# A change to a kernel

A Trainium2 kernel in raw Bass. Each change is traced through the code before it is run; then its result is given, and at the end why.

## The inputs

The reference program's inputs, by name, type and shape:

~~~text
x: float32 [16, 128, 256]
ctx_2048: float32 [16, 128, 256]
L0_xattn_Wh: float32 [2, 128, 128]
L0_xattn_wg_w: float32 [256, 256]
L0_xattn_wo_w: float32 [256, 256]
L0_xattn_gn_gamma: float32 [256]
L0_xattn_gn_beta: float32 [256]
L0_ffn_gate_w: float32 [8, 256]
L0_ffn_w_gate: float32 [8, 256, 176]
L0_ffn_w_up: float32 [8, 256, 176]
L0_ffn_w_down: float32 [8, 176, 256]
L0_ffn_shgate_w: float32 [256]
L0_ffn_shw_gate: float32 [256, 352]
L0_ffn_shw_up: float32 [256, 352]
L0_ffn_shw_down: float32 [352, 256]
L1_xattn_theta_w: float32 [64, 128]
L1_xattn_theta_b: float32 [64]
L1_xattn_phi_w: float32 [64, 128]
L1_xattn_phi_b: float32 [64]
L1_xattn_g_w: float32 [64, 128]
L1_xattn_g_b: float32 [64]
L1_xattn_ln_gamma: float32 [64, 256]
L1_xattn_ln_beta: float32 [64, 256]
L1_xattn_out_w: float32 [128, 64]
L1_xattn_out_b: float32 [128]
L1_ffn_w_gate: float32 [1024, 256]
L1_ffn_w_up: float32 [1024, 256]
L1_ffn_w_down: float32 [256, 1024]
~~~

## The kernel

This version passes the check below. Parts that the changes do not touch are left out, as marked.

~~~python
from contextlib import ExitStack
import concourse.bass as bass
from concourse import mybir
ALU = mybir.AluOpType
ACT = mybir.ActivationFunctionType
AX = mybir.AxisListType
F32 = mybir.dt.float32
F32R = mybir.dt.float32r
BF16 = mybir.dt.bfloat16
P = 128
NB = 16
D = 256
DC = D // P
HEADS, HD = 2, 128
NE, HE, HS = 8, 176, 352
HID = NE * HE + HS
NCH = -(-HID // P)
CH = [min(P, HID - P * j) for j in range(NCH)]
NROUTE = NE + 1
GT = 4
NG = NB // GT
GN = GT * P
# ... lines 23 to 52 left out
    def sb(self, name, shape, dt=F32, stack=None):
        return (stack or self.stack).enter_context(self.nc.sbuf_tensor(name, shape, dt))
# ... lines 55 to 76 left out
def norm_stats(dve, n, src, t, u, base=0):
    dve.bn_stats(n.stats[:, u], src).then_inc(n.stats_done[u], 1)
def stats_landed(dve, n, t, u, base=0):
    if not isinstance(t, int):
        dve.wait_ge(n.stats_done[u], t + base + 1)
def norm_aggr(dve, n, t, u, eps, base=0):
    if isinstance(t, int):
        dve.wait_ge(n.stats_done[u], t + base + 1)
    dve.bn_aggr(n.mv[:, u], n.stats[:, u]).then_inc(n.mv_done[u], 1)
    dve.wait_ge(n.mv_done[u], t + base + 1)
    dve.wait_ge(n.rstd_done[u], t + base)
    dve.tensor_scalar(n.ve[:, u:u + 1], n.mv[:, u, 1:2], eps, None, ALU.add).then_inc(n.ve_done[u], 1)
def norm_rstd(pool, n, half, t, u, base=0):
    pool.wait_ge(n.ve_done[u], t + base + 1)
    pool.tensor_tensor(n.rstd[:, u:u + 1], n.ve[:, u:u + 1], half[:, u:u + 1], ALU.pow).then_inc(n.rstd_done[u], 1)
def normalise(dve, n, out, src, t, u, base=0):
    dve.wait_ge(n.rstd_done[u], t + base + 1)
    dve.tensor_scalar(out, src, n.mv[:, u, 0:1], n.rstd[:, u:u + 1], ALU.subtract, ALU.mult).then_inc(n.h_done[u], 1)
def program(nc, a, out, upto="all"):
    with ExitStack() as stack:
        whole = Core(nc, stack)
        bank = [stack.enter_context(nc.psum_tensor(f"bank{i}", [P, 512], F32)) for i in range(8)]
        x = whole.sb("x", [P, NB, D])
        ident = whole.sb("ident", [P, P])
        identb = whole.sb("identb", [P, P], BF16)
        half = whole.sb("half", [P, 2])
        kept = whole.sb("kept", [P, NB, D])
        late_w = whole.sb("late_w", [P, 3, IC * D])
        wabs_part = whole.sb("wabs_part", [P, NG, 3])
        late_in = whole.sem("late_in")
        late = (kept, late_w, wabs_part, late_in)
        with ExitStack() as part:
            first_layers(nc, a, Core(nc, part), bank, x, ident, identb, half, late)
        if upto == "B":
            with nc.Block() as block:
                @block.sync
                def _(sp):
                    done = nc.alloc_semaphore(name="done")
                    sp.dma_start(out["x2"], x[:]).then_inc(done, 16)
                    sp.wait_ge(done, 16)
            return
        with ExitStack() as part:
            last_layers(nc, a, out, Core(nc, part), bank, x, ident, half, late)
def first_layers(nc, a, core, bank, x, ident, identb, half, late):
    sb, sem, sem2 = core.sb, core.sem, core.sem2
    h = sb("h", [P, 2, D])
    ln, gn = Norm(core, "ln"), Norm(core, "gn")
    s1 = ExitStack()
    v, late_w, wabs_part, late_in = late
    w = late_w[:, 0:2].rearrange("p i (b d) -> p (i b) d", b=NB // 2)
    w_raw = late_w[:, 2, 0:2 * WSTEP].rearrange("p (u n) -> p u n", u=2)
    ctxT = late_w[:, 2, 2 * WSTEP:2 * WSTEP + 2 * D].rearrange("p (u h s) -> p u h s", u=2, h=HEADS)
    s2 = ExitStack()
    w_hi = sb("w_hi", [P, WPACK], F32R, s2)
    w_lo = sb("w_lo", [P, WPACK], F32R, s2)
    h2_hi = sb("h2_hi", [P, NB, DC, P], F32R, s2)
# ... lines 133 to 139 stand in the diff
    wh = sb("wh", [P, HEADS, HD], F32, s3)
    whT = sb("whT", [P, HEADS, HD], F32, s3)
    whwh = sb("whwh", [P, HEADS, HD], F32, s3)
    wg = sb("wg", [P, DC, D], F32, s3)
    wo = sb("wo", [P, DC, D], F32, s3)
    decayT = sb("decayT", [P, HEADS, P], F32, s3)
    attT = sb("attT", [P, HEADS, P], F32, s3)
    gamma = sb("gamma", [P, D], F32, s3)
    beta = sb("beta", [P, D], F32, s3)
    nmr = sb("nmr", [P, 2], F32, s3)
    router = sb("router", [P, DC, P], F32, s3)
    router_hi = sb("router_hi", [P, DC, P], F32R, s3)
    router_lo = sb("router_lo", [P, DC, P], F32R, s3)
    y = sb("y", [P, 2, D], F32, s3)
    prod = sb("prod", [P, 2, D], F32, s3)
    prodT = sb("prodT", [P, 2, DC, P], F32, s3)
    s3.close()
    s5 = ExitStack()
    silu_g = sb("silu_g", [P, 2, GN], F32, s5)
    act_f = sb("act_f", [P, 2, GN], F32, s5)
    act_hi = sb("act_hi", [P, 2, GN], F32R, s5)
    act_lo = sb("act_lo", [P, 2, GN], F32R, s5)
    gate3 = sb("gate3", [P, NB, 3 * NROUTE], BF16, s5)
    s5.close()
    lgT = v[0:NROUTE, :, 0:P]
    lg = v[:, :, P:P + NROUTE]
# ... lines 166 to 172 stand in the diff
    middle = w[:, :, P + 48:P + 49]
    s2.close()
    s1.close()
    consts_in = sem("consts_in")
    cast_in = sem("cast_in")
    x_in = sem2("x_in")
    ctxT_in = sem2("ctxT_in")
    wraw_in = sem2("wraw_in")
    exponents = sem("exponents")
    wh_ready = sem("wh_ready")
    whwh_done = sem("whwh_done")
    hT_done = sem2("hT_done")
    hT_copied = sem2("hT_copied")
    v_done = sem2("v_done")
    v_copied = sem2("v_copied")
    r_done = sem2("r_done")
    r_copied = sem2("r_copied")
    w_done = sem2("w_done")
    w_copied = sem2("w_copied")
    scored = sem2("scored")
    whi_done = sem2("whi_done")
    wlo_done = sem2("wlo_done")
    att_masked = sem("att_masked")
    att_done = sem("att_done")
    router_split = sem("router_split")
    o_done = sem2("o_done")
    nmr_done = sem2("nmr_done")
    y_done = sem2("y_done")
    yg_done = sem2("yg_done")
    yb_done = sem2("yb_done")
    prod_done = sem2("prod_done")
    prodT_done = sem2("prodT_done")
    prodT_copied = sem2("prodT_copied")
    delta_done = sem2("delta_done")
    x1_done = sem2("x1_done")
    h2T_done = sem2("h2T_done")
    h2hi_done = sem2("h2hi_done")
    h2lo_done = sem2("h2lo_done")
    logitsT_done = sem("logitsT_done")
    logitsT_copied = sem("logitsT_copied")
    logits_done = sem("logits_done")
    routing = sem("routing")
    tanh_done = sem("tanh_done")
    gate3_done = sem("gate3_done")
    gatesT_done = sem("gatesT_done")
    gatesT_copied = sem("gatesT_copied")
    g_done = sem2("g_done")
    u_done = sem2("u_done")
    spread_done = sem2("spread_done")
    silu_done = sem2("silu_done")
    su_done = sem2("su_done")
    act_done = sem2("act_done")
    acthi_done = sem2("acthi_done")
    actlo_done = sem2("actlo_done")
    down_done = sem2("down_done")
    x2_done = sem("x2_done")
    psT, psV, psR, psW = [bank[0], bank[1]], bank[2], bank[3], bank[4]
    psS = [bank[5], bank[6]]
    psO, psPT, psD, psHT = [bank[0], bank[1]], bank[2], bank[3], [bank[4], bank[7]]
    psG, psU, psC, psY = bank[0:2], bank[2:4], bank[4:6], bank[6:8]
    def tokens(ap, g, c):
# ... lines 234 to 245 stand in the diff
            sp.dma_start(entry(x[:], t, u), a["x"].rearrange("(t u) p d -> t u p d", u=2)[bass.ds(t, 1), u].rearrange("o p d -> p (o d)")).then_inc(x_in[u], 16)
        def load_ctxT(t, u):
            sp.wait_ge(ctxT_in[u], 16 * t)
            sp.wait_ge(scored[u], t)
            sp.dma_start(ctxT[:, u], a["ctxT"].rearrange("p (t u) h s -> p t u h s", u=2)[:, bass.ds(t, 1), u].rearrange("p o h s -> p (o h) s")).then_inc(ctxT_in[u], 16)
        steps(sp, NB, [(0, load_x), (2, load_ctxT)])
        for u in range(2):
            sp.wait_ge(wlo_done[u], NB // 2)
        sp.wait_ge(gatesT_copied, 2)
        sp.dma_start(v[:], a["ctx"].rearrange("b p d -> p b d")).then_inc(late_in, 16)
        for i, src in enumerate(("qgate", "qup", "qdown")):
# ... lines 257 to 263 stand in the diff
            dve.wait_ge(x_in[u], 16 * (t + 1))
            dve.wait_ge(ln.h_done[u], t)
            norm_stats(dve, ln, entry(x[:], t, u), t, u)
        def s_aggr(t, u):
            norm_aggr(dve, ln, t, u, LN_EPS)
        def s_h(t, u):
            stats_landed(dve, ln, t + u, 1 - u)
            dve.wait_ge(hT_done[u], t)
            normalise(dve, ln, h[:, u], entry(x[:], t, u), t, u)
        def s_w(t, u):
            dve.wait_ge(w_done[u], t + 1)
            dve.tensor_scalar(entry(w[:], t, u), psW[:, 0:D], 0.0, None, ALU.max).then_inc(w_copied[u], 1)
        steps(dve, NB, [(3, s_w), (0, s_stats), (1, s_h), (0, s_aggr)])
        for u in range(2):
            dve.wait_ge(scored[u], NB // 2)
        for k in range(HEADS):
            dve.tensor_tensor(attT[:, k], psS[k][:, 0:P], decayT[:, k], ALU.mult).then_inc(att_masked, 1)
        dve.wait_ge(att_masked, HEADS)
        dve.scalar_tensor_tensor(out=attT[:], in0=attT[:], scalar=-1.0, in1=attT[:], op0=ALU.mult, op1=ALU.max).then_inc(att_masked, 1)
        dve.wait_ge(att_masked, HEADS + 1)
        dve.tensor_scalar(attT[:], attT[:], 1.0, None, ALU.max).then_inc(att_done, 1)
        def s_h2(t, u):
            dve.wait_ge(h2T_done[u], t)
            if not isinstance(t, int):
                dve.wait_ge(x1_done[u], t + 2)
            normalise(dve, ln, h[:, u], entry(x[:], t, u), t, u, NB // 2)
        def s_prod(t, u):
            stats_landed(dve, ln, t - 1, u, NB // 2)
            dve.wait_ge(yb_done[u], t + 1)
            dve.wait_ge(prodT_done[u], t)
            dve.tensor_tensor(prod[:, u], y[:, u], entry(w[:], t, u), ALU.mult).then_inc(prod_done[u], 1)
        def s_x1(t, u):
            dve.wait_ge(delta_done[u], t + 1)
            dve.tensor_tensor(entry(x[:], t, u), psD[:, 0:D], entry(x[:], t, u), ALU.add).then_inc(x1_done[u], 1)
        def s_stats2(t, u):
            if isinstance(t, int):
                dve.wait_ge(x1_done[u], t + 1)
            norm_stats(dve, ln, entry(x[:], t, u), t, u, NB // 2)
        def s_lo(t, u):
            dve.wait_ge(h2hi_done[u], t + 1)
            dve.tensor_tensor(entry(h2_lo[:], t, u), two(psHT[u]), entry(h2_hi[:], t, u).bitcast(F32),
                              ALU.subtract).then_inc(h2lo_done[u], 1)
        def s_aggr2(t, u):
            norm_aggr(dve, ln, t, u, LN_EPS, NB // 2)
        def s_gstats(t, u):
            dve.wait_ge(o_done[u], t + 1)
            norm_stats(dve, gn, psO[u][:, 0:D], t, u)
        def s_nmr(t, u):
            stats_landed(dve, gn, t + u, 1 - u)
            dve.wait_ge(gn.rstd_done[u], t + 1)
            dve.wait_ge(y_done[u], t)
            dve.scalar_tensor_tensor(out=nmr[:, u:u + 1], in0=gn.mv[:, u, 0:1], scalar=-1.0, in1=gn.rstd[:, u:u + 1],
                                     op0=ALU.mult, op1=ALU.mult).then_inc(nmr_done[u], 1)
        def s_gaggr(t, u):
            norm_aggr(dve, gn, t, u, GN_EPS)
        steps(dve, NB, [(0, s_gstats), (1, s_nmr), (0, s_gaggr), (4, s_x1), (6, s_h2), (4, s_stats2), (2, s_prod), (4, s_aggr2), (7, s_lo)])
        step = [0]
        def then(op):
# ... lines 322 to 337 stand in the diff
        then(dve.tensor_reduce(middle, mine, AX.X, ALU.add))
        then(dve.tensor_tensor(gate[:, :, 0:NE], lg[:, :, 0:NE], middle.to_broadcast([P, NB, NE]), ALU.subtract))
        then(dve.tensor_scalar(gate[:, :, NE:NROUTE], lg[:, :, NE:NROUTE], 0.5, None, ALU.mult))
        dve.wait_ge(tanh_done, 1)
        then(dve.scalar_tensor_tensor(out=gate, in0=gate, scalar=1.0, in1=chosen, op0=ALU.add, op1=ALU.mult))
        for q in range(3):
            part = gate3[:, :, q * NROUTE:(q + 1) * NROUTE]
            then(dve.tensor_copy(part, gate if q == 0 else rest))
            if q < 2:
                then(dve.tensor_tensor(rest, gate if q == 0 else rest, part, ALU.subtract))
# ... lines 348 to 354 stand in the diff
        dve.sem_inc(x2_done, 1)
        def weigh(g, j):
            u, n, m = j % 2, 7 * g + j // 2, CH[j]
            dve.wait_ge(silu_done[u], n + 2)
            dve.wait_ge(u_done[u], n + 1)
            dve.wait_ge(acthi_done[u], n + 1)
            dve.wait_ge(actlo_done[u], n + 1)
            dve.tensor_tensor(act_f[0:m, u], silu_g[0:m, u], psU[u][0:m, :], ALU.mult).then_inc(su_done[u], 1)
            dve.wait_ge(su_done[u], n + 2)
            dve.wait_ge(spread_done[u], n + 1)
            dve.tensor_tensor(act_f[0:m, u], act_f[0:m, u], psC[u][0:m, :], ALU.mult).then_inc(act_done[u], 1)
        def add_down(g):
            dve.wait_ge(down_done[0], 7 * g + 8)
            dve.wait_ge(down_done[1], 7 * g + 8)
            for k in range(2):
                xs = x[:].rearrange("p (g i) d -> p g i d", g=NG)[:, bass.ds(g, 1), 2 * k:2 * k + 2].rearrange("p o i d -> p (o i d)")
                dve.tensor_tensor(xs, psY[k][:, :], xs, ALU.add).then_inc(x2_done, 1)
        def group(g):
            for j in range(2, NCH):
                weigh(g, j)
            dve.wait_ge(late_in, 4 * 16)
            dve.tensor_reduce(wabs_part[:, bass.ds(g, 1)].rearrange("p o i -> p (o i)"),
                              late_w[:].rearrange("p i (g n) -> p g i n", g=NG)[:, bass.ds(g, 1)].rearrange("p o i n -> p (o i) n"),
                              AX.X, ALU.add, apply_absolute_value=True)
        weigh(0, 0)
        weigh(0, 1)
        with dve.Fori(0, NG - 1) as g:
            group(g)
            weigh(g + 1, 0)
            weigh(g + 1, 1)
            add_down(g)
        group(NG - 1)
        add_down(NG - 1)
    @block.gpsimd
    def _(pool):
        pool.dma_start(identb[:], a["ident"]).then_inc(cast_in, 16)
        pool.dma_start(spread[:], a["spread"]).then_inc(cast_in, 16)
        pool.memset(half[:], -0.5).then_inc(exponents, 1)
        pool.wait_ge(exponents, 1)
        def s_rstd(t, u):
            norm_rstd(pool, ln, half, t, u)
        def s_wlo(t, u):
            pool.wait_ge(whi_done[u], t + 1)
            pool.tensor_tensor(entry(w_lo[:].rearrange("p (b n) -> p b n", b=NB), t, u), w_raw[:, u],
                               entry(w_hi[:].rearrange("p (b n) -> p b n", b=NB), t, u).bitcast(F32), ALU.subtract).then_inc(wlo_done[u], 1)
        steps(pool, NB, [(0, s_rstd), (1, s_wlo)])
        pool.wait_ge(router_split, 1)
        pool.tensor_tensor(router_lo[:], router[:], router_hi[:].bitcast(F32), ALU.subtract).then_inc(router_split, 1)
        def s_rstd2(t, u):
            norm_rstd(pool, ln, half, t, u, NB // 2)
        def s_yg(t, u):
            pool.wait_ge(y_done[u], t + 1)
            pool.tensor_tensor(y[:, u], y[:, u], gamma[:], ALU.mult).then_inc(yg_done[u], 1)
        def s_yb(t, u):
            pool.wait_ge(yg_done[u], t + 1)
            pool.tensor_tensor(y[:, u], y[:, u], beta[:], ALU.add).then_inc(yb_done[u], 1)
        def s_grstd(t, u):
            pool.wait_ge(y_done[u], t)
            norm_rstd(pool, gn, half, t, u)
        steps(pool, NB, [(0, s_grstd), (1, s_yg), (5, s_rstd2), (1, s_yb)])
        for u in range(2):
            pool.sem_inc(actlo_done[u], 1)
        def low(g, j):
            u, n, m = j % 2, 7 * g + j // 2, CH[j]
            pool.wait_ge(acthi_done[u], n + 2)
            pool.tensor_tensor(act_lo[0:m, u], act_f[0:m, u], act_hi[0:m, u].bitcast(F32), ALU.subtract).then_inc(actlo_done[u], 1)
        with pool.Fori(0, NG) as g:
            for j in range(NCH):
                low(g, j)
    @block.scalar
    def _(act):
        def s_hT(t, u):
            act.wait_ge(hT_done[u], t + 1)
            act.wait_ge(w_done[u], t)
            act.activation(hT[:, u], two(psT[u]), ACT.Copy).then_inc(hT_copied[u], 1)
        def s_v(t, u):
            act.wait_ge(v_done[u], t + 1)
            act.activation(entry(v[:], t, u), psV[:, 0:D], ACT.Copy).then_inc(v_copied[u], 1)
        def s_r(t, u):
            act.wait_ge(r_done[u], t + 1)
            act.wait_ge(scored[u], t)
            act.activation(r[:, u], two(psR), ACT.Copy).then_inc(r_copied[u], 1)
        def load_wraw(t, u):
            act.wait_ge(wraw_in[u], 16 * t)
            act.wait_ge(wlo_done[u], t)
            act.dma_start(w_raw[:, u], a["wpack"].rearrange("p (t u n) -> p t u n", u=2, n=WSTEP)[:, bass.ds(t, 1), u].rearrange("p o n -> p (o n)")).then_inc(wraw_in[u], 16)
        def s_whi(t, u):
            act.wait_ge(wraw_in[u], 16 * (t + 1))
            act.activation(entry(w_hi[:].rearrange("p (b n) -> p b n", b=NB), t, u), w_raw[:, u], ACT.Copy).then_inc(whi_done[u], 1)
        steps(act, NB, [(0, load_wraw), (1, s_whi), (1, s_v), (1, s_r), (0, s_hT)])
        act.activation(router_hi[:], router[:], ACT.Copy).then_inc(router_split, 1)
        def s_h2hi(t, u):
            act.wait_ge(h2T_done[u], t + 1)
            act.activation(entry(h2_hi[:], t, u), two(psHT[u]), ACT.Copy).then_inc(h2hi_done[u], 1)
        def s_prodT(t, u):
            act.wait_ge(prodT_done[u], t + 1)
            act.wait_ge(delta_done[u], t)
            act.activation(prodT[:, u], two(psPT), ACT.Copy).then_inc(prodT_copied[u], 1)
        def s_y(t, u):
            act.wait_ge(nmr_done[u], t + 1)
            act.wait_ge(prod_done[u], t)
            act.activation(y[:, u], psO[u][:, 0:D], ACT.Identity, bias=nmr[:, u:u + 1],
                           scale=gn.rstd[:, u:u + 1]).then_inc(y_done[u], 1)
        steps(act, NB, [(7, s_h2hi), (0, s_y), (2, s_prodT)])
        for g in range(NG):
            act.wait_ge(logitsT_done, g + 1)
            act.activation(lgT[:, GT * g:GT * (g + 1)], bank[5 + g % 2][0:NROUTE, :].rearrange("q (b s) -> q b s", b=GT), ACT.Copy).then_inc(logitsT_copied, 1)
        act.wait_ge(routing, ROUTED)
        act.activation(gate, gate, ACT.Tanh).then_inc(tanh_done, 1)
        for u in range(2):
            act.sem_inc(silu_done[u], 1)
            act.sem_inc(acthi_done[u], 1)
        def silu(g, j):
            u, n, m = j % 2, 7 * g + j // 2, CH[j]
            act.wait_ge(g_done[u], n + 1)
            act.wait_ge(su_done[u], n + 1)
            act.activation(silu_g[0:m, u], psG[u][0:m, :], ACT.Silu).then_inc(silu_done[u], 1)
        def high(g, j):
            u, n, m = j % 2, 7 * g + j // 2, CH[j]
            act.wait_ge(act_done[u], n + 2)
            act.wait_ge(down_done[u], n + 1)
            act.activation(act_hi[0:m, u], act_f[0:m, u], ACT.Copy).then_inc(acthi_done[u], 1)
        with act.Fori(0, NG) as g:
            for j in range(NCH):
                silu(g, j)
# ... lines 480 to 486 stand in the diff
        pe.wait_ge(wh_ready, 1)
        def s_T(t, u):
            pe.wait_ge(ln.h_done[u], t + 1)
            pe.wait_ge(hT_copied[u], t)
            for c in range(DC):
                mm = pe.transpose(psT[u][:, c * P:(c + 1) * P], h[:, u, c * P:(c + 1) * P], ident[:])
            mm.then_inc(hT_done[u], 1)
        def s_v(t, u):
            pe.wait_ge(ctxT_in[u], 16 * (t + 1))
            pe.wait_ge(v_copied[1 - u], t + u)
            for k in range(HEADS):
                mm = pe.matmul(psV[:, k * P:(k + 1) * P], ctxT[:, u, k], wh[:, k], start=True, stop=True)
            mm.then_inc(v_done[u], 1)
        def s_r(t, u):
            pe.wait_ge(hT_copied[u], t + 1)
            pe.wait_ge(r_copied[1 - u], t + u)
            for k in range(HEADS):
                mm = pe.matmul(psR[:, k * P:(k + 1) * P], whwh[:, k], hT[:, u, k], start=True, stop=True)
            mm.then_inc(r_done[u], 1)
        def s_w(t, u):
            pe.wait_ge(w_copied[1 - u], t + u)
            for c in range(DC):
                mm = pe.matmul(psW[:, 0:D], hT[:, u, c], wg[:, c], start=(c == 0), stop=(c == DC - 1))
            mm.then_inc(w_done[u], 1)
        def s_score(t, u):
            pe.wait_ge(r_copied[u], t + 1)
            first = isinstance(t, int) and t == 0 and u == 0
            last = isinstance(t, int) and t == NB // 2 - 1 and u == 1
            for k in range(HEADS):
                mm = pe.matmul(psS[k][:, 0:P], ctxT[:, u, k], r[:, u, k], start=first, stop=last, skip_group_check=True)
            mm.then_inc(scored[u], 1)
        steps(pe, NB, [(0, s_T), (1, s_score), (0, s_v), (0, s_r), (0, s_w)], peel=4)
        def s_h2T(t, u):
            pe.wait_ge(ln.h_done[u], t + NB // 2 + 1)
            pe.wait_ge(h2lo_done[u], t)
            for c in range(DC):
                mm = pe.transpose(psHT[u][:, c * P:(c + 1) * P], h[:, u, c * P:(c + 1) * P], ident[:])
            mm.then_inc(h2T_done[u], 1)
        def s_wo(t, u):
            pe.wait_ge(prodT_copied[u], t + 1)
            pe.wait_ge(x1_done[1 - u], t + u)
            for c in range(DC):
                mm = pe.matmul(psD[:, 0:D], prodT[:, u, c], wo[:, c], start=(c == 0), stop=(c == DC - 1))
            mm.then_inc(delta_done[u], 1)
        def s_pT(t, u):
            pe.wait_ge(prod_done[u], t + 1)
            pe.wait_ge(prodT_copied[1 - u], t + u)
            for c in range(DC):
                mm = pe.transpose(psPT[:, c * P:(c + 1) * P], prod[:, u, c * P:(c + 1) * P], ident[:])
            mm.then_inc(prodT_done[u], 1)
        def s_o(t, u):
            pe.wait_ge(y_done[u], t)
            for k in range(HEADS):
                mm = pe.matmul(psO[u][:, k * HD:(k + 1) * HD], attT[:, k], entry(v[:], t, u)[:, k * HD:(k + 1) * HD],
                               start=True, stop=True)
            mm.then_inc(o_done[u], 1)
        for u in range(2):
            pe.wait_ge(v_copied[u], NB // 2)
            pe.wait_ge(w_copied[u], NB // 2)
# ... lines 546 to 554 stand in the diff
            for c in range(DC):
                for wt, xt in ((router_hi, h2_hi), (router_hi, h2_lo), (router_lo, h2_hi)):
                    mm = pe.matmul(bank[5 + g % 2][:, :], wt[:, c], xt[:, GT * g:GT * (g + 1), c], start=(n == 0), stop=(n == 5))
                    n += 1
# ... lines 559 to 572 stand in the diff
            u, n, m = j % 2, 7 * g + j // 2, CH[j]
            pe.wait_ge(act_done[u], n + 1)
            for ps, base, free, done in ((psG, 0, silu_done, g_done), (psU, DC * HID, su_done, u_done)):
                pe.wait_ge(free[u], n + 1)
                i = 0
                for c in range(DC):
                    cols = base + c * HID + j * P
                    for wt, xt in ((w_hi, h2_hi), (w_hi, h2_lo), (w_lo, h2_hi)):
# ... lines 581 to 586 stand in the diff
            u, n, m = j % 2, 7 * g + j // 2, CH[j]
            pe.wait_ge(actlo_done[u], n + 2)
            if j == 0:
                pe.wait_ge(x2_done, 2 * g + 1)
            cols = 2 * DC * HID + j * D
            for i in range(GT):
                for q, (at, wt) in enumerate(((act_hi, w_hi), (act_hi, w_lo), (act_lo, w_hi))):
                    mm = pe.matmul(psY[i // 2][:, (i % 2) * D:(i % 2 + 1) * D], at[0:m, u, i * P:(i + 1) * P], wt[0:m, cols:cols + D],
                                   start=(j == 0 and q == 0 and i % 2 == 0), stop=(j == NCH - 1 and q == 2 and i % 2 == 1),
                                   skip_group_check=True)
# ... lines 597 to 611 stand in the diff
def last_layers(nc, a, out, core, bank, x, ident, half, late):
    sb, sem, sem2 = core.sb, core.sem, core.sem2
    ctxn, late_w, wabs_part, late_in = late
    h = sb("h_late", [P, 2, D])
    ln = Norm(core, "ln_late")
    lnq = Norm(core, "ln_quant")
    thetaw = sb("thetaw", [P, P])
    gphiw = sb("gphiw", [P, P])
    outw = sb("outw", [P, P])
    projb = sb("projb", [P, 2])
    gb = sb("gb", [LAT, 1])
    outb = sb("outb", [P, 1])
    lngamma, lnbeta = (sb(n, [LAT, D]) for n in ("lngamma", "lnbeta"))
    mean64 = sb("mean64", [LAT, P])
    gphi = sb("gphi", [P, 2, D])
    theta = sb("theta", [P, 2, D])
    gx = sb("gx", [P, 2, 2, LAT])
    negmax = sb("negmax", [P, 2, 2])
    prob = sb("prob", [P, 2, 2, D])
    probsum = sb("probsum", [P, 2, 2])
    probinv = sb("probinv", [P, 2, 2])
    probT = sb("probT", [P, 2, 2, D])
    tx = sb("tx", [LAT, 2, D])
    tstats = sb("tstats", [LAT, 2, 6])
    tmv = sb("tmv", [LAT, 2, 2])
    tall = sb("tall", [LAT, 2, 2])
    tneg = sb("tneg", [LAT, 2])
    tve = sb("tve", [LAT, 2])
    trstd = sb("trstd", [LAT, 2])
    ty = sb("ty", [LAT, 2, D])
    th = sb("th", [P, 2, D])
    xc = sb("xc", [P, 2, D])
    wabs = sb("wabs", [P, 4])
    ones = sb("ones", [P, P])
    wscale = sb("wscale", [P, 4])
    thr = sb("thr", [P, 2, 3])
    wneg = sb("wneg", [P, 2, 3, P])
    wq = sb("wq", [P, 3, IC * D], BF16)
    hmax = sb("hmax", [P, 2, 3])
    yscale = sb("yscale", [P, 2, 3])
    qf = sb("qf", [P, 2, D])
    xqT = sb("xqT", [P, 2, DC, P], BF16)
    silu2 = sb("silu2", [P, 2, INNER])
    gu = sb("gu", [P, 2, INNER])
    gus = sb("gus", [P, 2, 4])
    oscale = sb("oscale", [P, 2])
    hqT = sb("hqT", [P, 2, IC, P], BF16)
    x4 = sb("x4", [P, 2, D])
    roundc = sb("roundc", [P, 2])
    small_in = sem("small_in")
    late_set = sem("late_set")
    wabs_done = sem("wabs_done")
# ... lines 664 to 707 left out
    psProj, psScore, psProbT, psTx, psOut, psGx, psMean = bank[0], bank[1:3], bank[3], bank[4], bank[5], bank[6], bank[7]
    psXq, psGate, psUp, psHq, psDown = bank[0], bank[1:3], bank[3:5], bank[5:7], bank[7]
# ... lines 710 to 713 left out
    def _(sp):
        for dst, src in ((gphiw, "gphiw"), (thetaw, "thetaw"), (projb, "projb"), (gb, "gb"), (outb, "outb"), (lngamma, "lngamma"),
                         (lnbeta, "lnbeta"), (outw, "outw")):
            sp.dma_start(dst[:], a[src]).then_inc(small_in, 16)
# ... lines 718 to 724 left out
    def _(dve):
        dve.tensor_reduce(wabs[:, 0:3], wabs_part[:].rearrange("p g i -> p i g"), AX.X, ALU.add).then_inc(wabs_done, 1)
# ... lines 727 to 729 left out
        dve.tensor_scalar(wscale[:, 0:2], psMean[:, 0:2], 1.0 / (INNER * D), Q_EPS, ALU.mult, ALU.add).then_inc(wscale_done, 1)
        dve.tensor_scalar(wscale[:, 3:4], psMean[:, 2:3], 1.0 / (INNER * D), Q_EPS, ALU.mult, ALU.add).then_inc(wscale_done, 1)
        dve.wait_ge(wscale_done, 2)
        for k, half_scale in enumerate((0.5, -0.5)):
            dve.tensor_scalar(thr[:, k, 0:2], wscale[:, 0:2], half_scale, None, ALU.mult).then_inc(wscale_done, 1)
            dve.tensor_scalar(thr[:, k, 2:3], wscale[:, 3:4], half_scale, None, ALU.mult).then_inc(wscale_done, 1)
        dve.tensor_scalar(wscale[:, 2:3], wscale[:, 1:2], 1.0 / 127.0, None, ALU.mult).then_inc(wscale_done, 1)
# ... lines 737 to 756 left out
        def c_var(t, u):
# ... lines 758 to 762 left out
            dve.scalar_tensor_tensor(out=tneg[:, u:u + 1], in0=tall[:, u, 0:1], scalar=tall[:, u, 0:1], in1=tall[:, u, 1:2],
                                     op0=ALU.mult, op1=ALU.subtract).then_inc(tstep[u], 1)
            dve.wait_ge(tstep[u], 4 * t + 4)
            dve.tensor_scalar(tve[:, u:u + 1], tneg[:, u:u + 1], -1.0, LN_EPS, ALU.mult, ALU.add).then_inc(tve_done[u], 1)
        def c_taggr(t, u):
# ... lines 768 to 771 left out
            dve.scalar_tensor_tensor(out=tmv[:, u, 1:2], in0=tmv[:, u, 0:1], scalar=tmv[:, u, 0:1], in1=tmv[:, u, 1:2],
                                     op0=ALU.mult, op1=ALU.add).then_inc(tstep[u], 1)
        def c_y1(t, u):
            dve.wait_ge(th_done[u], t)
            dve.wait_ge(tstep[u], 4 * t + 3)
            dve.scalar_tensor_tensor(out=ty[:, u], in0=tx[:, u], scalar=tall[:, u, 0:1], in1=lngamma[:],
                                     op0=ALU.subtract, op1=ALU.mult).then_inc(ty_done[u], 1)
        def c_y2(t, u):
            dve.wait_ge(ty_done[u], 2 * t + 1)
            dve.wait_ge(trstd_done[u], t + 1)
            dve.scalar_tensor_tensor(out=ty[:, u], in0=ty[:, u], scalar=trstd[:, u:u + 1], in1=lnbeta[:],
                                     op0=ALU.mult, op1=ALU.add).then_inc(ty_done[u], 1)
        def c_x3(t, u):
            dve.wait_ge(out_done[u], t + 1)
            dve.wait_ge(xc_done[u], t + 1)
            dve.scalar_tensor_tensor(out=entry(x[:], t, u), in0=psOut[:, 0:D], scalar=outb[:, 0:1], in1=xc[:, u],
                                     op0=ALU.add, op1=ALU.add).then_inc(x3_done[u], 1)
# ... lines 789 to 793 left out
        def c_wq(t, u):
            dve.wait_ge(wneg_done[u], t + 1)
            for i in range(3):
                op = dve.scalar_tensor_tensor(out=entry(wq[:, i].rearrange("p (b n) -> p b n", b=NB), t, u),
                                              in0=entry(late_w[:, i].rearrange("p (b n) -> p b n", b=NB), t, u), scalar=thr[:, 0, i:i + 1],
                                              in1=wneg[:, u, i], op0=ALU.is_gt, op1=ALU.subtract)
# ... lines 800 to 814 left out
        def d_hscale(t, u):
            dve.wait_ge(hmax_done[u], 3 * t + 1)
            dve.tensor_scalar(hmax[:, u, 1:2], hmax[:, u, 0:1], 1.0 / 127.0, Q_EPS, ALU.mult, ALU.add).then_inc(hmax_done[u], 1)
# ... lines 818 to 820 left out
            dve.tensor_scalar(yscale[:, u], wscale[:, 0:3], hmax[:, u, 1:2], None, ALU.mult).then_inc(qscale_done[u], 1)
        def d_gu(k):
            def stage(t, u):
# ... lines 824 to 826 left out
                dve.tensor_tensor(gu[:, u, k * 512:(k + 1) * 512], psUp[k][:, :], silu2[:, u, k * 512:(k + 1) * 512],
                                  ALU.mult).then_inc(gu_done[u], 1)
# ... lines 829 to 832 left out
        def d_guscale(t, u):
            dve.wait_ge(gumax_done[u], t + 1)
            dve.wait_ge(qscale_done[u], t + 1)
            dve.tensor_scalar(gus[:, u, 1:2], gus[:, u, 0:1], yscale[:, u, 2:3], Q_EPS, ALU.mult, ALU.add).then_inc(guscale_done[u], 1)
            dve.wait_ge(guscale_done[u], 4 * t + 1)
            dve.reciprocal(gus[:, u, 2:3], gus[:, u, 1:2]).then_inc(guscale_done[u], 1)
            dve.tensor_scalar(oscale[:, u:u + 1], gus[:, u, 1:2], wscale[:, 3:4], None, ALU.mult).then_inc(guscale_done[u], 1)
            dve.wait_ge(guscale_done[u], 4 * t + 3)
            dve.tensor_scalar(gus[:, u, 3:4], gus[:, u, 2:3], yscale[:, u, 1:2], None, ALU.mult).then_inc(guscale_done[u], 1)
        def d_x4(t, u):
            dve.wait_ge(down2_done[u], t + 1)
            dve.wait_ge(stored[u], 16 * t)
            dve.scalar_tensor_tensor(out=x4[:, u], in0=psDown[:, 0:D], scalar=oscale[:, u:u + 1], in1=entry(x[:], t, u),
                                     op0=ALU.mult, op1=ALU.add).then_inc(x4_done[u], 1)
# ... lines 847 to 849 left out
    def _(pool):
        pool.memset(ones[:], 1.0).then_inc(late_set, 1)
# ... lines 852 to 855 left out
        def c_prob(t, u):
            pool.wait_ge(inv_done[u], t + 1)
            pool.tensor_tensor(prob[:, u], prob[:, u], probinv[:, u].unsqueeze(2).to_broadcast([P, 2, D]), ALU.mult).then_inc(prob_done[u], 1)
        def c_xc(t, u):
            pool.wait_ge(x3_done[u], t)
            pool.tensor_tensor(xc[:, u], entry(x[:], t, u), entry(ctxn[:], t, u), ALU.add).then_inc(xc_done[u], 1)
# ... lines 862 to 932 left out
    def _(pe):
        pe.wait_ge(late_set, 5)
        pe.wait_ge(wabs_done, 1)
        pe.matmul(psMean[:, 0:3], ones[:], wabs[:, 0:3], start=True, stop=True).then_inc(wtotal_done, 1)
# ... lines 937 to 943 left out
        def c_gx(t, u):
            pe.wait_ge(proj_copied[u], 2 * t + 1)
            pe.wait_ge(gx_copied[1 - u], t + u)
            for k in range(2):
                mm = pe.transpose(psGx[:, k * P:(k + 1) * P], gphi[:, u, k * P:(k + 1) * P], ident[:])
# ... lines 949 to 955 left out
        def c_probT(t, u):
            pe.wait_ge(prob_done[u], t + 1)
            pe.wait_ge(probT_copied[1 - u], t + u)
            for sh in range(2):
                for th_ in range(2):
                    mm = pe.transpose(psProbT[:, sh * D + th_ * P:sh * D + (th_ + 1) * P], prob[:, u, th_, sh * P:(sh + 1) * P], ident[:])
# ... lines 962 to 981 left out
        def d_xqT(t, u):
            pe.wait_ge(qf_done[u], t + 1)
            pe.wait_ge(xqT_copied[1 - u], t + u)
            for c in range(DC):
                mm = pe.transpose(psXq[:, c * P:(c + 1) * P], qf[:, u, c * P:(c + 1) * P], ident[:])
# ... lines 987 to 1000 left out
        def d_hqT(k):
            def stage(t, u):
                pe.wait_ge(guround_done[u], t + 1)
                pe.wait_ge(hqT_copied[1 - u], 2 * (t + u))
                for c in range(4):
                    n = (4 * k + c) * P
                    mm = pe.transpose(psHq[k][:, c * P:(c + 1) * P], silu2[:, u, n:n + P], ident[:])
# ... lines 1008 to 1013 left out
                mm = pe.matmul(psDown[:, 0:D], hqT[:, u, c], wq[:, 2, c * D:(c + 1) * D], start=(c == 0), stop=(c == IC - 1))
            mm.then_inc(down2_done[u], 1)
        steps(pe, NB, [(1, d_up), (3, d_down), (2, d_hqT(1)), (0, d_xqT), (2, d_hqT(0)), (0, d_gate)])
def kernel(x, ctx_2048, L0_xattn_Wh, L0_xattn_wg_w, L0_xattn_wo_w, L0_xattn_gn_gamma, L0_xattn_gn_beta,
           L0_ffn_gate_w, L0_ffn_w_gate, L0_ffn_w_up, L0_ffn_w_down, L0_ffn_shgate_w, L0_ffn_shw_gate,
           L0_ffn_shw_up, L0_ffn_shw_down, L1_xattn_theta_w, L1_xattn_theta_b, L1_xattn_phi_w,
           L1_xattn_phi_b, L1_xattn_g_w, L1_xattn_g_b, L1_xattn_ln_gamma, L1_xattn_ln_beta,
           L1_xattn_out_w, L1_xattn_out_b, L1_ffn_w_gate, L1_ffn_w_up, L1_ffn_w_down):
    import numpy as np
    import concourse.bacc as bacc
    from concourse.bass_utils import run_bass_kernel_spmd
    arr = np.asarray
    c = np.ascontiguousarray
    def rows(m):
        return c(m.reshape(-1, P, m.shape[1]).transpose(1, 0, 2))
    def side(experts, shared):
        return np.concatenate([arr(experts).transpose(1, 0, 2).reshape(D, -1), arr(shared)], 1)
    down = np.concatenate([arr(L0_ffn_w_down).reshape(-1, D), arr(L0_ffn_shw_down), np.zeros((NCH * P - HID, D), np.float32)], 0)
    gates = np.concatenate([arr(L0_ffn_gate_w), arr(L0_ffn_shgate_w)[None], np.zeros((P - NROUTE, D), np.float32)], 0)
    wh = arr(L0_xattn_Wh)
    none = np.zeros((P, P - LAT), np.float32)
    arrays = {
        "x": c(arr(x)), "ctx": c(arr(ctx_2048)),
        "ctxT": c(arr(ctx_2048).reshape(NB, P, HEADS, HD).transpose(3, 0, 2, 1)),
        "wh": c(wh.transpose(1, 0, 2)), "whT": c(wh.transpose(2, 0, 1)),
        "wg": rows(arr(L0_xattn_wg_w)), "wo": rows(arr(L0_xattn_wo_w)),
        "gamma": c(np.broadcast_to(arr(L0_xattn_gn_gamma), (P, D))),
        "beta": c(np.broadcast_to(arr(L0_xattn_gn_beta), (P, D))),
        "wpack": c(np.concatenate([rows(m).reshape(P, -1) for m in
                                   (side(L0_ffn_w_gate, L0_ffn_shw_gate), side(L0_ffn_w_up, L0_ffn_shw_up), down)], 1)),
        "router": rows(c(gates.T)),
        "thetaw": c(np.concatenate([none, arr(L1_xattn_theta_w).T], 1)),
        "gphiw": c(np.concatenate([arr(L1_xattn_g_w).T, arr(L1_xattn_phi_w).T], 1)),
        "outw": c(np.concatenate([arr(L1_xattn_out_w).T, none.T], 0)),
        "projb": c(np.stack([np.concatenate([none[0], arr(b)]) for b in (L1_xattn_theta_b, L1_xattn_phi_b)], 1)),
        "gb": c(arr(L1_xattn_g_b)[:, None]), "outb": c(arr(L1_xattn_out_b)[:, None]),
        "lngamma": c(arr(L1_xattn_ln_gamma)), "lnbeta": c(arr(L1_xattn_ln_beta)),
        "qgate": rows(arr(L1_ffn_w_gate).T), "qup": rows(arr(L1_ffn_w_up).T), "qdown": rows(arr(L1_ffn_w_down).T),
        **constants(),
    }
    nc = bacc.Bacc("TRN2", target_bir_lowering=False, num_devices=1)
    aps = {k: nc.dram_tensor(f"in_{k}", m.shape, mybir.dt.from_np(m.dtype), kind="ExternalInput").ap() for k, m in arrays.items()}
    out = nc.dram_tensor("out", (NB, P, D), F32, kind="ExternalOutput").ap()
    program(nc, aps, out)
    r = run_bass_kernel_spmd(nc, [{f"in_{k}": m for k, m in arrays.items()}], core_ids=[0])
    return r.results[0]["out"]
def constants():
    import numpy as np
    gamma = 1.0 - 2.0 ** (-5.0 - np.arange(HEADS))
    late = np.arange(P)[None, :] - np.arange(P)[:, None]
    mask = np.where(late[None] <= 0, gamma[:, None, None] ** late[None].astype(np.float64), 0.0)
    mask = mask / np.sqrt(mask.sum(-1))[:, None, :]
    spread = np.zeros((3, NROUTE, NCH * P), np.float32)
# ... lines 1067 to 1076 stand in the diff
~~~

## The check

Each version is built for the chip and then run in the instruction-level simulator with its race detector on. The run must end, and the outputs must be finite and agree with the reference within bounds. A version can fail by a data race, a semaphore race, a deadlock, NaN or inf, wrong values, a read of memory that it has not written, or a refusal by the build. The simulator fills memory that was never written with NaN and refuses most reads of bytes that still belong to an earlier tile.

## Change 1, to the kernel above

~~~diff
--- before.py
+++ after.py
@@ -133,7 +133,6 @@
     h2_lo = sb("h2_lo", [P, NB, DC, P], F32R, s2)
     gates = sb("gates", [3 * NROUTE, NB, P], BF16, s2)
     spread = sb("spread", [3 * NROUTE, NCH * P], BF16, s2)
-    before = sb("before", [P, NE, NE], F32, s2)
     s3 = ExitStack()
     hT = sb("hT", [P, 2, DC, P], F32, s3)
     r = sb("r", [P, 2, HEADS, P], F32, s3)
@@ -166,7 +165,6 @@
     gate = v[:, :, P + 16:P + 16 + NROUTE]
     rest = v[:, :, P + 32:P + 32 + NROUTE]
     above = w[:, :, 0:NE * NE].rearrange("p b (e f) -> p b e f", e=NE)
-    equal = w[:, :, NE * NE:2 * NE * NE].rearrange("p b (e f) -> p b e f", e=NE)
     rank = w[:, :, P:P + NE]
     chosen = w[:, :, P + 16:P + 16 + NROUTE]
     mine = w[:, :, P + 32:P + 32 + NE]
@@ -234,12 +232,12 @@
         return ap[:].rearrange("p (g b) c s -> p g b c s", g=NG)[:, bass.ds(g, 1), :, c].rearrange("p o b s -> p (o b) s")
     core.stack.callback(core.end)
     block = core.stack.enter_context(nc.Block())
-    ROUTED = 12
+    ROUTED = 9
     @block.sync
     def _(sp):
         for dst, src in ((ident, "ident"), (whT, "whT"), (wh, "wh")):
             sp.dma_start(dst[:], a[src]).then_inc(consts_in, 16)
-        for dst, src in ((wg, "wg"), (decayT, "decayT"), (wo, "wo"), (gamma, "gamma"), (beta, "beta"), (router, "router"), (before, "before")):
+        for dst, src in ((wg, "wg"), (decayT, "decayT"), (wo, "wo"), (gamma, "gamma"), (beta, "beta"), (router, "router")):
             sp.dma_start(dst[:], a[src]).then_inc(consts_in, 16)
         def load_x(t, u):
             sp.wait_ge(x_in[u], 16 * t)
@@ -257,7 +255,7 @@
             sp.dma_start(late_w[:, i], a[src].rearrange("p c n -> p (c n)")).then_inc(late_in, 16)
     @block.vector
     def _(dve):
-        dve.wait_ge(consts_in, 10 * 16)
+        dve.wait_ge(consts_in, 9 * 16)
         dve.wait_ge(whwh_done, 1)
         dve.tensor_copy(whwh[:], two(bank[0])).then_inc(wh_ready, 1)
         def s_stats(t, u):
@@ -322,16 +320,17 @@
             step[0] += 1
             op.then_inc(routing, 1)
             dve.wait_ge(routing, step[0])
+        dve.memset(chosen, 0.5)
+        then(dve.memset(above, 0.0))
         dve.wait_ge(logits_done, 1)
-        then(dve.tensor_copy(lg, bank[0][:, 0:16 * NB].rearrange("p (b e) -> p b e", b=NB)[:, :, 0:NROUTE]))
-        other = lg[:, :, 0:NE].unsqueeze(2).to_broadcast([P, NB, NE, NE])
-        own = lg[:, :, 0:NE].unsqueeze(3).to_broadcast([P, NB, NE, NE])
-        dve.memset(chosen, 0.5).then_inc(routing, 1)
-        dve.tensor_tensor(above, other, own, ALU.is_gt).then_inc(routing, 1)
-        step[0] += 2
-        then(dve.tensor_tensor(equal, other, own, ALU.is_equal))
-        then(dve.tensor_tensor(equal, equal, before[:].unsqueeze(1).to_broadcast([P, NB, NE, NE]), ALU.mult))
-        then(dve.tensor_tensor(above, above, equal, ALU.add))
+        then(dve.tensor_copy(lg, bank[7][:, 0:16 * NB].rearrange("p (b e) -> p b e", b=NB)[:, :, 0:NROUTE]))
+        for e in range(NE):
+            own = lg[:, :, e:e + 1]
+            if e:
+                op = dve.tensor_tensor(above[:, :, e, 0:e], lg[:, :, 0:e], own.to_broadcast([P, NB, e]), ALU.is_ge)
+            if e < NE - 1:
+                op = dve.tensor_tensor(above[:, :, e, e + 1:NE], lg[:, :, e + 1:NE], own.to_broadcast([P, NB, NE - 1 - e]), ALU.is_gt)
+        then(op)
         then(dve.tensor_reduce(rank, above, AX.X, ALU.add))
         then(dve.tensor_scalar(chosen[:, :, 0:NE], rank, 2.0, 0.5, ALU.is_lt, ALU.mult))
         then(dve.tensor_tensor(mine, chosen[:, :, 0:NE], lg[:, :, 0:NE], ALU.mult))
@@ -348,7 +347,7 @@
         dve.sem_inc(gate3_done, 1)
         dve.wait_ge(gatesT_done, 1)
         for k in range(2):
-            dve.tensor_copy(gates[:, 8 * k:8 * (k + 1)], bank[2 + k][0:3 * NROUTE, :].bitcast(BF16).rearrange("q (b s) -> q b s", b=8)).then_inc(gatesT_copied, 1)
+            dve.tensor_copy(gates[:, 8 * k:8 * (k + 1)], bank[4 + k][0:3 * NROUTE, :].bitcast(BF16).rearrange("q (b s) -> q b s", b=8)).then_inc(gatesT_copied, 1)
         for u in range(2):
             dve.sem_inc(su_done[u], 1)
             dve.sem_inc(act_done[u], 1)
@@ -480,7 +479,7 @@
                 high(g, j)
     @block.tensor
     def _(pe):
-        pe.wait_ge(consts_in, 10 * 16)
+        pe.wait_ge(consts_in, 9 * 16)
         for k in range(HEADS):
             mm = pe.matmul(bank[0][:, k * P:(k + 1) * P], whT[:, k], whT[:, k], start=True, stop=True)
         mm.then_inc(whwh_done, 1)
@@ -546,9 +545,9 @@
         pe.wait_ge(att_done, 1)
         steps(pe, NB, [(4, s_pT), (0, s_o), (4, s_wo), (7, s_h2T)])
         pe.wait_ge(router_split, 2)
-        for u in range(2):
-            pe.wait_ge(h2lo_done[u], NB // 2)
         for g in range(NG):
+            for u in range(2):
+                pe.wait_ge(h2lo_done[u], GT // 2 * (g + 1))
             if g >= 2:
                 pe.wait_ge(logitsT_copied, g - 1)
             n = 0
@@ -559,14 +558,8 @@
             mm.then_inc(logitsT_done, 1)
         pe.wait_ge(logitsT_copied, NG)
         for b in range(NB):
-            mm = pe.transpose(bank[0][:, 16 * b:16 * b + NROUTE], lgT[:, b], ident[0:NROUTE, 0:NROUTE])
+            mm = pe.transpose(bank[7][:, 16 * b:16 * b + NROUTE], lgT[:, b], ident[0:NROUTE, 0:NROUTE])
         mm.then_inc(logits_done, 1)
-        pe.wait_ge(gate3_done, 1)
-        pe.wait_ge(cast_in, 32)
-        for b in range(NB):
-            mm = pe.transpose(bank[2 + b // 8][0:3 * NROUTE, :].bitcast(BF16)[:, (b % 8) * P:(b % 8 + 1) * P], gate3[:, b], identb[:])
-        mm.then_inc(gatesT_done, 1)
-        pe.wait_ge(gatesT_copied, 2)
         for u in range(2):
             pe.sem_inc(down_done[u], 1)
         def up(g, j):
@@ -581,6 +574,8 @@
                         mm = pe.matmul(ps[u][0:m, :], wt[:, cols:cols + m], tokens(xt, g, c), start=(i == 0), stop=(i == 5))
                         i += 1
                 mm.then_inc(done[u], 1)
+        def spread_gates(g, j):
+            u, m = j % 2, CH[j]
             pe.matmul(psC[u][0:m, :], spread[:, j * P:j * P + m], gates[:].rearrange("q (g b) s -> q g (b s)", g=NG)[:, bass.ds(g, 1)].rearrange("q o n -> q (o n)"),
                       start=True, stop=True).then_inc(spread_done[u], 1)
         def down(g, j):
@@ -597,15 +592,26 @@
             mm.then_inc(down_done[u], 1)
         up(0, 0)
         up(0, 1)
+        pe.wait_ge(gate3_done, 1)
+        pe.wait_ge(cast_in, 32)
+        for b in range(NB):
+            mm = pe.transpose(bank[4 + b // 8][0:3 * NROUTE, :].bitcast(BF16)[:, (b % 8) * P:(b % 8 + 1) * P], gate3[:, b], identb[:])
+        mm.then_inc(gatesT_done, 1)
+        pe.wait_ge(gatesT_copied, 2)
+        spread_gates(0, 0)
+        spread_gates(0, 1)
         with pe.Fori(0, NG - 1) as g:
             for j in range(2, NCH):
                 up(g, j)
+                spread_gates(g, j)
                 down(g, j - 2)
             for j in range(2):
                 up(g + 1, j)
+                spread_gates(g + 1, j)
                 down(g, NCH - 2 + j)
         for j in range(2, NCH):
             up(NG - 1, j)
+            spread_gates(NG - 1, j)
             down(NG - 1, j - 2)
         for j in range(2):
             down(NG - 1, NCH - 2 + j)
@@ -1067,10 +1073,8 @@
     for e in range(NE):
         spread[:, e, e * HE:(e + 1) * HE] = 1.0
     spread[:, NE, NE * HE:HID] = 1.0
-    before = np.broadcast_to(np.tril(np.ones((NE, NE), np.float32), -1), (P, NE, NE))
     return {
         "ident": np.eye(P, dtype=np.float32),
         "decayT": np.ascontiguousarray((mask / np.sqrt(HD)).transpose(2, 0, 1).astype(np.float32)),
         "spread": spread.reshape(3 * NROUTE, NCH * P),
-        "before": np.ascontiguousarray(before),
     }
~~~

### Trace

**Step 1. Hunks in order.**
- `before` is removed (an s2 tensor). The `equal` view of `w` is removed.
- `ROUTED` goes from 12 to 9.
- sync: the `before` load goes. `consts_in` waits in vector and tensor go from 160 to 144.
- vector: `chosen` and `above` are memset ahead of `logits_done`. The logits are read from bank 7 instead of bank 0. `above` is filled by per-expert compares, `is_ge` below the diagonal and `is_gt` above it.
- vector: `gates` is copied from banks 4 and 5 instead of 2 and 3.
- tensor: the `h2lo_done` wait moves inside the router loop. Logit transposes go to bank 7. The block that waits `gate3_done` and `cast_in`, transposes `gate3` and waits `gatesT_copied` is removed from its place ahead of `up(0, 0)`.
- tensor: the spread matmul leaves `up` and becomes `spread_gates`. The `gate3` block is put back after `up(0, 1)`, into banks 4 and 5.
- host: the `before` constant goes.

**Step 2. Constant loads.** Loads on `consts_in`: ident, whT, wh (3), then wg, decayT, wo, gamma, beta, router (6). That is 9, or 144, and both waits ask for `9 * 16`. No printed reader of `before` is left. The count closes.

**Step 3. The `routing` count.** `then` runs on: memset of `above` (1), `lg` copy (2), the last compare (3), `rank` (4), `chosen` (5), `mine` (6), `middle` (7), `gate[0:NE]` (8), `gate[NE:NROUTE]` (9). The scalar engine waits `routing` at 9, then applies tanh to `gate`, and vector waits `tanh_done` only after the ninth. `step[0]` advances only inside `then`, so every wait equals the increments made so far. This closes.

**Step 4. The rank values.** The old form gave `above[e, f] = (lg[f] > lg[e]) + (lg[f] == lg[e]) * before[e, f]`, with `before` one where f < e. The new form gives for f < e `lg[f] >= lg[e]`, for f > e `lg[f] > lg[e]`, and the diagonal stays 0 from the memset. For e = 0 only the second branch runs, over f = 1..7. For e = 3 the first covers 0..2 and the second 4..7. For e = 7 only the first runs, over 0..6, and `op` is that instruction, so `then(op)` increments on the last one issued. The values agree.

The earlier compares carry no semaphore. The Trainium skill's PSUM page calls the VectorE queue strict FIFO and has engine-attached updates fire on completion. The `rank` read follows a wait on the last compare, with the other thirteen ahead of it in the same queue. The `chosen` memset likewise precedes the awaited `above` memset. The operands are SBUF views over all 128 partitions, so they start in one quadrant.

**Step 5. The early memsets.** `chosen` and `above` lie in `w`. The printed reader of `w` in this phase is `s_prod`, a vector instruction, and before the memsets vector waits `delta_done` in `s_x1`, which tensor raises only behind `prod_done` (through `prodT_done` and `prodT_copied`). The scalar engine's `lgT` and vector's `lg` are in `v`, which is other memory. Nothing conflicts.

**Step 6. The router loop.** Group g reads blocks 4g to 4g+3, that is entries t = 2g and 2g+1 for each u. The wait is `h2lo_done[u] >= 2 * (g + 1)`: 2, 4, 6, 8. `s_lo` waits `h2hi_done` before its increment, so both `h2_hi` and `h2_lo` of those blocks have landed. The matmuls write banks 5 and 6, while late `s_h2hi` and `s_lo` read banks 4 and 7. Reuse at g = 2 and 3 waits `logitsT_copied` at 1 and 2. This is sound.

**Step 7. Logits in bank 7.** Bank 7 is `psHT[1]`. By g = 3 the tensor engine has seen `h2lo_done` at 8 for both u, so the last scalar and vector reads of bank 7 are over before the transposes write it. Vector reads it after `logits_done`. The move closes.

**Step 8. The moved gate transposes: does anything ahead of them depend on them?** The tensor engine's order is now: logit transposes with `logits_done`, `sem_inc(down_done)`, `up(0, 0)`, `up(0, 1)`, `wait_ge(gate3_done, 1)`, `wait_ge(cast_in, 32)`, transposes, `gatesT_done`.

`up(0, 0)` has u = 0, n = 0. Its first line is `pe.wait_ge(act_done[u], n + 1)`, so `act_done[0] >= 1`. The increments of `act_done` are two: the seed `dve.sem_inc(act_done[u], 1)` and the end of `weigh`. Both are on the vector engine.

**Step 9. Where the seed stands.** The vector order is:
- `dve.sem_inc(gate3_done, 1)`
- `dve.wait_ge(gatesT_done, 1)`
- two copies into `gates`, each adding to `gatesT_copied`
- `dve.sem_inc(su_done[u], 1)`, `dve.sem_inc(act_done[u], 1)`
- later, `weigh(0, 0)`.

That hunk changes only the bank index of the copy; the seeds stay after the wait. `gatesT_done` is incremented only by the last `gate3` transpose, which the tensor engine issues after `up(0, 1)`.

So tensor stands at `act_done[0] >= 1` with the value 0, and vector stands at `gatesT_done >= 1` with the value 0. In the old order the tensor engine transposed first and only then entered `up`, so the seed always came.

**Step 10. Could another path release it?** The semaphore bases agree with a start from 0: `high(0, 0)` waits `act_done` at 2, one seed plus one `weigh`. The scalar engine seeds `silu_done` and `acthi_done` after tanh, but not `act_done`. Even past this wait, the `psU` part of `up(0, 0)` waits `su_done[0] >= 1`, whose seed sits behind the same `gatesT_done`. The PE's reorder window pulls only LDWEIGHTS ahead; matmuls stay in program order, so the transposes cannot pass the blocked `up`. Nothing else increments `gatesT_done`.

**Step 11. The rest, briefly.** Each `spread_gates` follows its `up`, whose `act_done` wait covers the previous use of `psC[u]`, except for the first two, which follow the `gatesT_copied` wait. Banks 4 and 5 for `gate3` are free of `psHT` and router readers by then. sync also waits `gatesT_copied` at 2 and is blocked with the others.

**Step 12. Weighing.** The routing arithmetic, banks and counts hold up. One fault remains, and it holds on every schedule: a two-engine cycle between `act_done[0]` on tensor and `gatesT_done` on vector. No race or wrong value was found ahead of it. The forecast is that the run never gets past the first `up`, and ends as a deadlock.

Verdict before the run: it deadlocks (chance of passing: 3 in 100).

### Result

The version deadlocked.

~~~text
DeadlockException: Deadlock detected!
simulate(): machine quiescent with 9 timeline(s) still parked — deadlock:
  Core 0: DVE waits for PE, PE waits for DVE.
  The program has branches, so an instruction said to be still to come may never run.
  Core 0: DVE is stuck at I-746 (TensorCopy, kernel.py:350): gatesT_done (Sem189) is 0 and must be >= 1. PE I-2093 (Matmult, kernel.py:598) would add 1, but comes 42 instructions after I-2047, where PE is stuck.
  Core 0: PE is stuck at I-2047 (EventSemaphore, just before kernel.py:574): act_done0 (Sem201) is 0 and must be >= 1. DVE I-749 (EventSemaphore, just after kernel.py:350) would add 1, but comes 3 instructions after I-746, where DVE is stuck; 14 more instructions would add to it.
  Core 0: ACT is stuck at I-1540 (EventSemaphore, just before kernel.py:470): g_done0 (Sem191) is 0 and must be >= 1. PE I-2053 (Matmult, kernel.py:574) would add 1, but comes 6 instructions after I-2047, where PE is stuck; 13 more instructions would add to it.
  Core 0: SP is stuck at I-135 (DMACopy, kernel.py:253): gatesT_copied (Sem190) is 0 and must be >= 2. DVE I-746 (TensorCopy, kernel.py:350) would add 1, but DVE is stuck at it; 1 more instruction would add to it.
  Core 0: PL is stuck at I-1220 (TensorTensor, kernel.py:419): acthi_done0 (Sem203) is 1 and must be >= 2. ACT I-1
~~~

## Trying a fix

Steps 8 to 10 found it: PE I-2047 is `up(0, 0)` wanting `act_done0` at 1, DVE I-746 wants `gatesT_done` at 1. The seeds must precede that wait; ahead of the routing memsets they leave the moved `up` calls free of `gate3`.

~~~diff
--- before.py
+++ after.py
@@ -321,4 +321,7 @@
             op.then_inc(routing, 1)
             dve.wait_ge(routing, step[0])
+        for u in range(2):
+            dve.sem_inc(su_done[u], 1)
+            dve.sem_inc(act_done[u], 1)
         dve.memset(chosen, 0.5)
         then(dve.memset(above, 0.0))
@@ -349,7 +352,4 @@
         for k in range(2):
             dve.tensor_copy(gates[:, 8 * k:8 * (k + 1)], bank[4 + k][0:3 * NROUTE, :].bitcast(BF16).rearrange("q (b s) -> q b s", b=8)).then_inc(gatesT_copied, 1)
-        for u in range(2):
-            dve.sem_inc(su_done[u], 1)
-            dve.sem_inc(act_done[u], 1)
         dve.sem_inc(x2_done, 1)
         def weigh(g, j):
~~~

Both seeds now come before any wait on the moved transposes, and `silu_done` is seeded after tanh, which needs only `logits_done`. Counts stay the same. The risk is `up` writing banks 0 to 3 early, but the logits are in bank 7 and the earlier readers are ordered through `prodT_copied`, `ln.h_done` and `h2lo_done`. The `x2_done` seed stays late, so bank 7 is not overwritten before its read. A hidden second fault is the main doubt. Chance of passing: 88 in 100.

The patched version passed the check.

The run confirms that the earlier seeds break the cycle and that no second fault hid behind it; the patched version was not run on a chip. It cures the fault and adds no order. "Free of `gate3`" holds, yet `up(0, 0)` still waits for `silu_done`, seeded after tanh, so its matmuls cannot overlap the rank work. That the earlier readers of banks 0 to 3 are over also leans on `steps`, whose definition is left out. `x2_done` is not bank 7's only guard: `down` also waits `actlo_done`, behind `weigh`.

## Why change 1 failed

Engines run their own streams in order and meet only through semaphores, so a seed counts only from its place in its own engine's stream. This comes from the code and the message. Before the change the transposes and `pe.wait_ge(gatesT_copied, 2)` stood ahead of `up(0, 0)`, so the seeds always came. The Trainium skill's debugging page lists unsatisfiable semaphore waits as a cause of hangs, so a chip would hang too (not run).

The trace in hindsight. Steps 8 to 10 decided it, and they hold: the `act_done` wait in `up(0, 0)` set against the seed behind `gatesT_done`. The message bears out step 10's release check: ACT is stuck past its own seeds, and no other increment frees PE.

Recounted: 9 loads make 144; `then` runs nine times before tanh; the compares are 14, so thirteen precede the last; the router waits are 2, 4, 6, 8. The deciding steps 8 to 10 rest on printed lines; step 6 also leans on `entry`, whose definition is left out.

The patched version keeps the rank compares, bank moves and router waits of steps 4 to 7 and 11, so their closings stand in the simulator.

To carry over. When a block of waits and work is moved later on one engine, find the increments, seeds included, that other engines issue only after a wait for that block's signal, directly or through a third engine. Then check that nothing now placed ahead of the block needs one of them.
